# Ordering of the output-projection and ternary-weight preparation inside the tail of the layer-1 attention pipeline

A Trainium2 kernel in raw Bass, reviewed for correctness before it was run.

## The reference

~~~python
import numpy as np
import jax
import jax.numpy as jnp
def _softmax(x, axis=-1):
    return jax.nn.softmax(x, axis=axis)
def _gelu(x):
    return jax.nn.gelu(x, approximate=True)
def _silu(x):
    return jax.nn.silu(x)
def _sigmoid(x):
    return jax.nn.sigmoid(x)
def _layernorm(x, axis=-1, eps=1e-05):
    m = jnp.mean(x, axis=axis, keepdims=True)
    v = jnp.var(x, axis=axis, keepdims=True)
    return (x - m) / jnp.sqrt(v + eps)
def _scatter_add(tgt, idx, src, axis=0):
    return tgt.at[idx].add(src)
def _segment_sum(src, seg, n):
    return jax.ops.segment_sum(src, seg, n)
kernel_name = 'mk_xattn_ffn_d2_seqx_r4_e722a4'
def setup_inputs(seed: int=0):
    np.random.seed(seed)
    _w = jnp.asarray
    def _rec_inputs():
        import jax
        import jax.numpy as jnp
        _rk = jax.random.key(seed)
        x = 7.22e-05 + 1 * jax.random.normal(jax.random.fold_in(_rk, 1), (4, 512, 512), jnp.float32)
        _lenS = 512 - jax.random.randint(jax.random.fold_in(_rk, 7), (4,), 0, max(1, 512 // 4) + 1, jnp.int32)
        _lenS2 = 512 - jax.random.randint(jax.random.fold_in(_rk, 8), (4,), 0, max(1, 512 // 4) + 1, jnp.int32)
        _ctx_1024P = jax.random.normal(jax.random.fold_in(_rk, 11), (4, 16, 256), jnp.float32)
        _ctx_1024c = jax.random.dirichlet(jax.random.fold_in(_rk, 511), 0.3 * jnp.ones((16,), jnp.float32), (4, 512))
        _ctx_1024t = jnp.einsum('bsk,bkd->bsd', _ctx_1024c, _ctx_1024P)
        _ctx_1024t = _ctx_1024t * jax.lax.rsqrt(jnp.mean(jnp.square(_ctx_1024t)) + 1e-12) * 0.953939
        ctx_1024 = 2.81802e-05 + 1.00001 * (_ctx_1024t + 0.3 * jax.random.normal(jax.random.fold_in(_rk, 611), (4, 512, 256), jnp.float32))
        fside_BxSx2_0 = jax.random.uniform(jax.random.fold_in(_rk, 12), (4, 512, 2), jnp.float32, 0.0, 0.999707)
        return (x, ctx_1024, fside_BxSx2_0)
    x, ctx_1024, fside_BxSx2_0 = _rec_inputs()
    def _L0_xattn_setup():
        import jax, jax.numpy as jnp
        import numpy as np
        key = jax.random.key(seed)
        ks = jax.random.split(key, 6)
        B, L, N, C, D = (8, 128, 512, 256, 128)
        return {'teacher_logits': jax.random.normal(ks[0], (B, L, N), dtype=jnp.float32), 'teacher_features': jax.random.normal(ks[1], (B, N, C), dtype=jnp.float32), 'Wq': jax.random.normal(ks[2], (D, C), dtype=jnp.float32) * (1.0 / np.sqrt(C)), 'bq': jnp.zeros((D,), dtype=jnp.float32), 'Wk': jax.random.normal(ks[3], (D, C), dtype=jnp.float32) * (1.0 / np.sqrt(C)), 'bk': jnp.zeros((D,), dtype=jnp.float32)}
    _L0_xattn_all = _L0_xattn_setup()
    _L0_xattn_in = {k: v for k, v in _L0_xattn_all.items() if k in ('Wq', 'bq', 'Wk', 'bk')}
    del _L0_xattn_all
    def _L0_ffn_setup():
        import jax, jax.numpy as jnp
        import numpy as np
        B, S, D, DFF = (4, 1024, 512, 2048)
        CAPACITY_FACTOR = 0.5
        K = int(CAPACITY_FACTOR * S)
        key = jax.random.key(seed)
        ks = jax.random.split(key, 5)
        hidden_states = jax.random.normal(ks[0], (B, S, D), dtype=jnp.float32)
        router_weight = jax.random.normal(ks[1], (D,), dtype=jnp.float32) * 0.02
        router_bias = jnp.zeros((1,), dtype=jnp.float32)
        w1 = jax.random.normal(ks[2], (D, DFF), dtype=jnp.float32) * (1.0 / np.sqrt(D))
        b1 = jnp.zeros((DFF,), dtype=jnp.float32)
        w2 = jax.random.normal(ks[3], (DFF, D), dtype=jnp.float32) * (1.0 / np.sqrt(DFF))
        b2 = jnp.zeros((D,), dtype=jnp.float32)
        return {'hidden_states': hidden_states, 'router_weight': router_weight, 'router_bias': router_bias, 'w1': w1, 'b1': b1, 'w2': w2, 'b2': b2}
    _L0_ffn_all = _L0_ffn_setup()
    _L0_ffn_in = {k: v for k, v in _L0_ffn_all.items() if k in ('router_weight', 'router_bias', 'w1', 'b1', 'w2', 'b2')}
    del _L0_ffn_all
    def _L1_xattn_setup():
        import jax, jax.numpy as jnp
        import numpy as np
        DIM = 512
        CTX_DIM = 256
        N_HEADS = 32
        HEAD_DIM = DIM // N_HEADS
        POS_DIM = 2
        B, N, CTXN = (2, 512, 512)
        ROPE_BASE = 10000.0
        def apply_axial_rope(x, pos):
            b, n, h, d = x.shape
            p = pos.shape[-1]
            dpa = d // p
            half = dpa // 2
            freqs = ROPE_BASE ** (-jnp.arange(half, dtype=x.dtype) / half)
            ang = pos[..., :, None] * freqs
            cos = jnp.cos(ang)[:, :, None, :, :]
            sin = jnp.sin(ang)[:, :, None, :, :]
            xr = x.reshape(b, n, h, p, half, 2)
            x1, x2 = (xr[..., 0], xr[..., 1])
            out = jnp.stack([x1 * cos - x2 * sin, x1 * sin + x2 * cos], axis=-1)
            return out.reshape(b, n, h, d)
        key = jax.random.key(seed)
        ks = jax.random.split(key, 8)
        x = jax.random.normal(ks[0], (B, N, DIM), jnp.float32)
        ctx = jax.random.normal(ks[1], (B, CTXN, CTX_DIM), jnp.float32)
        pos_map = jax.random.uniform(ks[2], (B, N, POS_DIM), jnp.float32)
        ctx_pos_map = jax.random.uniform(ks[3], (B, CTXN, POS_DIM), jnp.float32)
        Wq = jax.random.normal(ks[4], (DIM, DIM), jnp.float32) / np.sqrt(DIM)
        Wkv = jax.random.normal(ks[5], (CTX_DIM, 2 * DIM), jnp.float32) / np.sqrt(CTX_DIM)
        Wout = jax.random.normal(ks[6], (DIM, DIM), jnp.float32) / np.sqrt(DIM)
        bout = jnp.zeros((DIM,), jnp.float32)
        return {'x': x, 'ctx': ctx, 'pos_map': pos_map, 'ctx_pos_map': ctx_pos_map, 'Wq': Wq, 'Wkv': Wkv, 'Wout': Wout, 'bout': bout}
    _L1_xattn_all = _L1_xattn_setup()
    _L1_xattn_in = {k: v for k, v in _L1_xattn_all.items() if k in ('Wq', 'Wkv', 'Wout', 'bout')}
    del _L1_xattn_all
    def _L1_ffn_setup():
        import jax, jax.numpy as jnp
        import numpy as np
        B, S, D_IN, D_OUT = (4, 512, 512, 512)
        EPS = 1e-10
        key = jax.random.key(seed)
        kx, kw, kb = jax.random.split(key, 3)
        x = jax.random.normal(kx, (B, S, D_IN), dtype=jnp.float32)
        weight = jax.random.normal(kw, (D_OUT, D_IN), dtype=jnp.float32) * 0.02
        bias = jax.random.normal(kb, (D_OUT,), dtype=jnp.float32) * 0.02
        return {'x': x, 'weight': weight, 'bias': bias}
    _L1_ffn_all = _L1_ffn_setup()
    _L1_ffn_in = {k: v for k, v in _L1_ffn_all.items() if k in ('weight', 'bias')}
    del _L1_ffn_all
    return {'x': x, 'ctx_1024': ctx_1024, 'fside_BxSx2_0': fside_BxSx2_0, 'L0_xattn_Wq': _L0_xattn_in['Wq'], 'L0_xattn_bq': _L0_xattn_in['bq'], 'L0_xattn_Wk': _L0_xattn_in['Wk'], 'L0_xattn_bk': _L0_xattn_in['bk'], 'L0_ffn_router_weight': _L0_ffn_in['router_weight'], 'L0_ffn_router_bias': _L0_ffn_in['router_bias'], 'L0_ffn_w1': _L0_ffn_in['w1'], 'L0_ffn_b1': _L0_ffn_in['b1'], 'L0_ffn_w2': _L0_ffn_in['w2'], 'L0_ffn_b2': _L0_ffn_in['b2'], 'L1_xattn_Wq': _L1_xattn_in['Wq'], 'L1_xattn_Wkv': _L1_xattn_in['Wkv'], 'L1_xattn_Wout': _L1_xattn_in['Wout'], 'L1_xattn_bout': _L1_xattn_in['bout'], 'L1_ffn_weight': _L1_ffn_in['weight'], 'L1_ffn_bias': _L1_ffn_in['bias']}
def reference(x, ctx_1024, fside_BxSx2_0, L0_xattn_Wq, L0_xattn_bq, L0_xattn_Wk, L0_xattn_bk, L0_ffn_router_weight, L0_ffn_router_bias, L0_ffn_w1, L0_ffn_b1, L0_ffn_w2, L0_ffn_b2, L1_xattn_Wq, L1_xattn_Wkv, L1_xattn_Wout, L1_xattn_bout, L1_ffn_weight, L1_ffn_bias):
    import jax
    import jax.numpy as jnp
    def _L0_xattn_ref(teacher_logits, teacher_features, Wq, bq, Wk, bk):
        import jax, jax.numpy as jnp
        import numpy as np
        query = jnp.einsum('bnc,dc->bnd', teacher_features, Wq) + bq
        key = jnp.einsum('bnc,dc->bnd', teacher_features, Wk) + bk
        energy = jnp.einsum('bnd,bmd->bnm', query, key)
        attention = jax.nn.softmax(energy, axis=-1)
        x_m = jnp.einsum('bln,bmn->blm', teacher_logits, attention)
        return x_m
    def _L0_ffn_ref(hidden_states, router_weight, router_bias, w1, b1, w2, b2):
        import jax, jax.numpy as jnp
        import numpy as np
        B, S, D, DFF = (4, 1024, 512, 2048)
        CAPACITY_FACTOR = 0.5
        K = int(CAPACITY_FACTOR * S)
        b, s, d = hidden_states.shape
        scores = jnp.einsum('bsd,d->bs', hidden_states, router_weight) + router_bias[0]
        top_scores, indices = jax.lax.top_k(scores, K)
        weights = jax.nn.sigmoid(top_scores)
        selected = jnp.take_along_axis(hidden_states, indices[:, :, None], axis=1)
        h = jax.nn.gelu(jnp.einsum('bkd,df->bkf', selected, w1) + b1)
        processed = jnp.einsum('bkf,fd->bkd', h, w2) + b2
        weighted = processed * weights[:, :, None]
        flat = hidden_states.reshape(b * s, d)
        flat_idx = (indices + jnp.arange(b)[:, None] * s).reshape(-1)
        out = flat.at[flat_idx].add(weighted.reshape(b * K, d))
        return out.reshape(b, s, d)
    def _L1_xattn_ref(x, ctx, pos_map, ctx_pos_map, Wq, Wkv, Wout, bout):
        import jax, jax.numpy as jnp
        import numpy as np
        DIM = 512
        CTX_DIM = 256
        N_HEADS = 32
        HEAD_DIM = DIM // N_HEADS
        POS_DIM = 2
        B, N, CTXN = (2, 512, 512)
        ROPE_BASE = 10000.0
        def apply_axial_rope(x, pos):
            b, n, h, d = x.shape
            p = pos.shape[-1]
            dpa = d // p
            half = dpa // 2
            freqs = ROPE_BASE ** (-jnp.arange(half, dtype=x.dtype) / half)
            ang = pos[..., :, None] * freqs
            cos = jnp.cos(ang)[:, :, None, :, :]
            sin = jnp.sin(ang)[:, :, None, :, :]
            xr = x.reshape(b, n, h, p, half, 2)
            x1, x2 = (xr[..., 0], xr[..., 1])
            out = jnp.stack([x1 * cos - x2 * sin, x1 * sin + x2 * cos], axis=-1)
            return out.reshape(b, n, h, d)
        b, n, _ = x.shape
        ctx_n = ctx.shape[1]
        q = (x @ Wq).reshape(b, n, N_HEADS, HEAD_DIM)
        k, v = jnp.split(ctx @ Wkv, 2, axis=-1)
        k = k.reshape(b, ctx_n, N_HEADS, HEAD_DIM)
        v = v.reshape(b, ctx_n, N_HEADS, HEAD_DIM)
        q = apply_axial_rope(q, pos_map)
        k = apply_axial_rope(k, ctx_pos_map)
        scale = 1.0 / np.sqrt(HEAD_DIM).astype(np.float32)
        logits = jnp.einsum('bqhd,bkhd->bhqk', q, k) * scale
        w = jax.nn.softmax(logits, axis=-1)
        attn = jnp.einsum('bhqk,bkhd->bqhd', w, v)
        attn = attn.reshape(b, n, N_HEADS * HEAD_DIM)
        return attn @ Wout + bout
    def _L1_ffn_ref(x, weight, bias):
        import jax, jax.numpy as jnp
        import numpy as np
        B, S, D_IN, D_OUT = (4, 512, 512, 512)
        EPS = 1e-10
        scale = jnp.mean(jnp.abs(weight))
        w_t = jnp.clip(jnp.round(weight / (scale + EPS)), -1.0, 1.0)
        w_ste = weight + jax.lax.stop_gradient(w_t * scale - weight)
        return jnp.einsum('bsi,oi->bso', x, w_ste) + bias
    x = x + _L0_xattn_ref(_layernorm(x, axis=-1), ctx_1024, L0_xattn_Wq, L0_xattn_bq, L0_xattn_Wk, L0_xattn_bk)
    x = x + _L0_ffn_ref(_layernorm(x, axis=-1), L0_ffn_router_weight, L0_ffn_router_bias, L0_ffn_w1, L0_ffn_b1, L0_ffn_w2, L0_ffn_b2)
    x = x + _L1_xattn_ref(_layernorm(x, axis=-1), ctx_1024, fside_BxSx2_0, fside_BxSx2_0, L1_xattn_Wq, L1_xattn_Wkv, L1_xattn_Wout, L1_xattn_bout)
    x = x + _L1_ffn_ref(_layernorm(x, axis=-1), L1_ffn_weight, L1_ffn_bias)
    return x
_drawn_inputs = setup_inputs
def setup_inputs(seed=0):
    import zlib
    import numpy as np
    out = dict(_drawn_inputs(seed))
    spreads = {'L0_xattn_bq': (0.0, 0.1),
     'L0_xattn_bk': (0.0, 0.8),
     'L0_ffn_b1': (0.0, 0.547),
     'L0_ffn_b2': (0.0, 0.38),
     'L1_xattn_bout': (0.0, 0.1)}
    factors = {'fside_BxSx2_0': 4.19, 'L1_ffn_bias': 6.75}
    for name, (base, spread) in spreads.items():
        noise = np.random.default_rng([zlib.crc32(name.encode()), seed]).standard_normal(out[name].shape)
        drawn = base * np.exp(spread * noise) if base else spread * noise
        out[name] = jnp.asarray(drawn.astype(out[name].dtype))
    for name, factor in factors.items():
        out[name] = (out[name] * factor).astype(out[name].dtype)
    return out
~~~

## The kernel before

This version deadlocked:

~~~text
DeadlockException: Deadlock detected!
simulate(): machine quiescent with 18 timeline(s) still parked — deadlock:
  core 0 I-2526: parked on SemWait { wait: SyncWait { sync_type: semaphore, id: 166, ant_name: Some("tn_sum"), wait_mode: sem_ge_imm, wait_value: Some(1), wait_reg: None }, receive_overhead_ns: 12 }
  core 0 I-253: parked on SemWait { wait: SyncWait { sync_type: semaphore, id: 150, ant_name: Some("v_free"), wait_mode: sem_ge_imm, wait_value: Some(573), wait_reg: None }, receive_overhead_ns: 0 }
  core 0 I-3674: parked on SemWait { wait: SyncWait { sync_type: semaphore, id: 153, ant_name: Some("lt_ready"), wait_mode: sem_ge_imm, wait_value: Some(241), wait_reg: None }, receive_overhead_ns: 4 }
  core 0 I-5590: parked on SemWait { wait: SyncWait { sync_type: semaphore, id: 162, ant_name: Some("cw_ld"), wait_mode: sem_ge_imm, wait_value: Some(32), wait_reg: None }, receive_overhead_ns: 7 }
  core 0 I-5591: parked on DeviceAcquire { device: Engine { engine: DVE, component: WAIT_STAGE }, role: OTHER, parts: DeviceParts { mask: 65535, mode: 0 } }
  core 0 I-5593: parked on DeviceAcquire { device: Engine { engine: DVE, component: WAIT_STAGE }, role: OTHER, parts: DeviceParts { mask: 65535, mode: 0 } }
  core 0 I-5595: parked on DeviceAcquire { device: Engine { engine: DVE, component: WAIT_STAGE }, role: OTHER, parts: DeviceParts { mask: 65535, mode: 0 } }
[cut]
~~~

Parts that the change does not touch are left out, as marked.

~~~python
from contextlib import ExitStack
import concourse.bass as bass
import concourse.mybir as mybir
import numpy as np
F32 = mybir.dt.float32
F32R = mybir.dt.float32r
ACT = mybir.ActivationFunctionType
ALU = mybir.AluOpType
AX = mybir.AxisListType
P = 128
B, S, D = 4, 512, 512
C = 256
DQK = 128
DFF = 2048
H, HD = 32, 16
NT = S // P
KF = D // P
KC = C // P
FB = DFF // 512
W = 512
LN_EPS = 1e-5
TERNARY_EPS = 1e-10
ROPE_BASE = 10000.0
HALF = 4
QUADS = H // 4
PAIRS = 2
ROW_MAX = 48
RING = 4
NQ = B * QUADS
A_PER = 18
A_RING = 3
E_BANK = 4
def attention_step(s):
    order = []
    for slot in range(8):
# ... lines 36 to 46 left out
        if slot == 5:
            order.append(("O", s - 1, 0))
    return [e for e in order if 0 <= e[1] < NQ]
V_NUMBER = {}
for _s in range(-3, NQ + 1):
    for _e in attention_step(_s):
        if _e[0] in ("M", "R", "O"):
            V_NUMBER[_e] = len(V_NUMBER)
C2_HEAD = range(-3, 1)
C2_BODY = 4
C2_LOOPS = (NQ - 4) // C2_BODY
C2_TAIL = range(1 + C2_BODY * C2_LOOPS, NQ + 1)
V_PER = 18 * C2_BODY
def build(nc, t):
    with ExitStack() as ctx:
        def sb(name, shape, dt=F32, stack=ctx):
            return stack.enter_context(nc.sbuf_tensor(name, shape, dt))
        def sem(name):
            return ctx.enter_context(nc.semaphore(name))
        banks = ctx.enter_context(nc.psum_tensor("banks", [P, 8, W], F32))
# ... lines 67 to 119 left out
        ab.close()
        qr = sb("qr", [P, NQ, NT, 64])
        kr_stack = ExitStack()
        kr = sb("kr", [P, NQ, NT, 64], F32, kr_stack)
        even_place = ExitStack()
        sb("even_place", [P, 4, KF, 512], F32, even_place)
        vr_stack = ExitStack()
        vr = sb("vr", [P, NQ, NT, 64], F32, vr_stack)
        wqh, wql = even[0], even[1]
        wkvh, wkvl = (w[:].rearrange("p k n -> p (k n)").rearrange("p (k n) -> p k n", k=KC) for w in even[2:])
# ... lines 130 to 157 left out
        tern = sb("tern", [P, KF, D], F32R)
        wraw = sb("wraw", [P, KF, D])
        boutb = sb("bout_sb", [P, D])
        biasb = sb("bias_sb", [P, D])
# ... lines 162 to 186 left out
        ot_init = sem("ot_init")
        cw_ld, cw_hi, cw_lo, ld_cb = sem("cw_ld"), sem("cw_hi"), sem("cw_lo"), sem("ld_cb")
        tn_sum, tn_all, tn_scale, tn_done = (sem("tn_" + n) for n in ("sum", "all", "scale", "done"))
        at_copy, o_ready, o_free, o_hi = sem("at_copy"), sem("o_ready"), sem("o_free"), sem("o_hi")
# ... lines 191 to 197 left out
        STARTED = (f1_gelu, f2_free, g_lo, g_hi, q_free, q_ready, rope_done, dt_lo, ln_xn)
        N_CONST = 10
# ... lines 200 to 205 left out
        A_HEAD = 10
        HI_HEAD, HI_PER = 10, 14
# ... lines 208 to 220 left out
        def _(sp):
            for counted in STARTED:
                sp.sem_inc(counted, 1)
            for j, name in enumerate(("l0_wq", "l0_wk")):
                sp.dma_start(wqk[:, j], t[name].rearrange("(k p) d -> p k d", p=P)).then_inc(ld_const, 16)
            for dst, name in ((bqk, "bqk"), (ident, "ident"), (minus_half, "minus_half"), (b1, "b1"), (rb, "rb"),
                              (rw, "rw"), (b2, "b2"), (pos, "pos")):
                sp.dma_start(dst[:], t[name]).then_inc(ld_const, 16)
            for b in range(B):
                if b:
                    sp.wait_ge(ct_lo, b)
                sp.dma_start(ct[:], t["ctx"][b].rearrange("(k p) n -> p k n", p=P)).then_inc(ld_ct, 16)
                sp.dma_start(x[:, NT * b:NT * (b + 1), :], t["x"][b].rearrange("(i p) d -> p i d", p=P)).then_inc(ld_x, 16)
                sp.wait_ge(ld_x, 16 * (b + 1))
            sp.wait_ge(x_b2, NT * B)
            sp.wait_ge(a_ready, a_first(B - 1) + 8)
            def wait_slot(n):
                if n >= 4:
                    sp.wait_ge(w_hi, 2 * (n - 3))
                    sp.wait_ge(w_lo, 2 * (n - 3))
            for n in range(FB * 4):
                fb, c = divmod(n, 4)
                wait_slot(n)
                sp.dma_start(wst[:, c, 0], t["w1"][c * P:(c + 1) * P, fb * 512:(fb + 1) * 512]).then_inc(w_ld, 16)
                sp.dma_start(wst[:, c, 1], t["w2"][(4 * fb + c) * P:(4 * fb + c + 1) * P, :]).then_inc(w_ld, 16)
                sp.wait_ge(w_ld, 32 * (n + 1))
            for n in range(FB * 4, FB * 4 + 4):
                c = n % 4
                wait_slot(n)
                sp.dma_start(wst[:, c, 0], t["l1_wq"][c * P:(c + 1) * P, :]).then_inc(w_ld, 16)
                k, half = divmod(c, 2)
                sp.dma_start(wst[:, c, 1], t["l1_wkv"][k * P:(k + 1) * P, half * 512:(half + 1) * 512]).then_inc(w_ld, 16)
                sp.wait_ge(w_ld, 32 * (n + 1))
            sp.wait_ge(f2_free, 1 + 4 * B * FB)
            sp.wait_ge(w_lo, 2 * 4 * (FB + 1))
            with sp.Fori(0, B) as b:
                sp.wait_ge(dt_lo, 1 + b)
                sp.dma_start(dt_[:], t["ctx"][b].rearrange("(k p) n -> p k n", p=P)).then_inc(dt_ld, 16)
            def max_rows(it, q):
                sp.wait_ge(v_free, V_NUMBER["R", q, 0] + 1 + (V_PER * it if it is not None else 0))
                for pr in range(PAIRS):
                    for hp in range(2):
                        row = 4 * pr + 2 * hp
                        sp.dma_start(f32(qst[64 * hp + ROW_MAX:64 * hp + ROW_MAX + 2, q % RING, pr, :]),
                                     mrow[row:row + 2, q % 2, :]).then_inc(mx_dma, 16)
            sp.wait_ge(q_ready, 1 + 16 * B)
            for s in C2_HEAD:
                for kind, q, _ in attention_step(s):
                    if kind == "R":
                        max_rows(None, q)
            with sp.Fori(0, C2_LOOPS) as it:
                for j in range(C2_BODY):
                    max_rows(it, 2 + j)
            sp.wait_ge(stg_done, NQ)
            for n, name in enumerate(("l1_wout", "l1_wt")):
                if n:
                    sp.wait_ge(cw_hi, 1)
                    sp.wait_ge(cw_lo, 1)
                sp.dma_start(wraw[:], t[name].rearrange("(k p) n -> p k n", p=P)).then_inc(cw_ld, 16)
                if n == 0:
                    for s in C2_TAIL:
                        for kind, q, _ in attention_step(s):
                            if kind == "R":
                                max_rows(None, q)
            sp.wait_ge(va_done, NQ)
            sp.wait_ge(v_free, len(V_NUMBER))
            sp.dma_start(boutb[:], t["bout"]).then_inc(ld_cb, 16)
            sp.dma_start(biasb[:], t["bias"]).then_inc(ld_cb, 16)
            for b in range(B):
                sp.wait_ge(o_free, back_first(b) + 8 if b < B - 1 else 16 * B)
                sp.dma_start(t["out"][b].rearrange("(i p) d -> p i d", p=P), x[:, b * NT:(b + 1) * NT, :]).then_inc(st_out, 16)
            sp.wait_ge(st_out, 16 * B)
        @block.tensor
        def _(pe):
            def transposes(dst_bank, src, rows=P):
                for i in range(NT):
                    last = pe.transpose(dst_bank[0:rows, i * P:(i + 1) * P], src(i), ident[:])
                return last
            def product(dst, terms):
                for n, (a_, b_) in enumerate(terms):
                    last = pe.matmul(dst, a_, b_, start=(n == 0), stop=(n == len(terms) - 1))
                return last
            pe.wait_ge(ld_const, 16 * N_CONST)
            pe.wait_ge(wqk_lo, 1)
            pe.wait_ge(wqk_hi, 1)
            def a_bank(n0, n):
                first = n0 + n - A_RING + 1
                if not isinstance(first, int) or first > 0:
                    pe.wait_ge(a_free, first)
                return bank[a_slot(n0, n)]
            def qk_energy(b, n0, n):
                pe.wait_ge(ct_hi, b + 1)
                pe.wait_ge(ct_lo, b + 1)
                for j in range(2):
                    product(a_bank(n0, n + j), [m for k in range(KC) for m in three(
                        wqkh[:, j, k, :], wqkl[:, j, k, :], cth[:, k, :], ctl[:, k, :])]).then_inc(a_ready, 1)
                pe.wait_ge(a_free, n0 + n + 2)
                for i in range(NT):
                    rows = slice(i * P, (i + 1) * P)
                    if not isinstance(b, int):
                        pe.wait_ge(e_exp, NT * b)
                    product(bank[E_BANK + i], three(qh[:, rows], ql[:, rows], kh[:], kl[:])).then_inc(e_ready, 1)
            def transposed(src, ready, value, n0, n):
                pe.wait_ge(ready, value)
                for k in range(KF):
                    transposes(a_bank(n0, n + k), lambda i: src[:, i, k * P:(k + 1) * P]).then_inc(a_ready, 1)
            def ln_att(n0):
                pe.wait_ge(a_free, n0)
                for i in range(NT):
                    rows = slice(i * P, (i + 1) * P)
                    product(a_bank(n0, i), [m for k in range(NT) for m in three(
                        xth[:, k, rows], xtl[:, k, rows], atth[:, k, :], attl[:, k, :])]).then_inc(a_ready, 1)
# ... lines 333 to 347 left out
            for fb in range(FB):
# ... lines 349 to 351 left out
                with pe.Fori(0, B) as b:
# ... lines 353 to 361 left out
                    for f in range(4):
                        pe.wait_ge(g_hi, 1 + 4 * it + f + 1)
                        pe.wait_ge(g_lo, 1 + 4 * it + f + 1)
                        for i in range(NT):
                            rows = slice(i * P, (i + 1) * P)
                            terms = three(gh[:, f, rows], gl[:, f, rows], w2h[par][:, f, :], w2l[par][:, f, :])
                            for n, (a_, b_) in enumerate(terms):
                                last = pe.matmul(bank[4 + i], a_, b_, start=(f == 0 and n == 0),
                                                 stop=(f == 3 and n == 2))
# ... lines 371 to 375 left out
            with pe.Fori(0, B) as b:
# ... lines 377 to 391 left out
                for i in range(NT):
                    rows = slice(i * P, (i + 1) * P)
                    product(q_bank(12 + i), [m for k in range(KF) for m in three(
                        yth[:, k, rows], ytl[:, k, rows], wqh[:, k, :], wql[:, k, :])]).then_inc(q_ready, 1)
            def event(it, kind, q, n):
                def wait(sem_, first, per):
                    if it is not None:
# ... lines 399 to 401 left out
                def v_bank():
                    number = V_NUMBER[kind, q, n]
                    wait(v_free, number - 1, V_PER)
                    return bank[6 + number % 2]
                ring = q % RING
                if kind == "S":
                    pr, what = divmod(n, 2)
                    if n == 0:
                        wait(stg_done, q + 1, C2_BODY)
                    wait(s_done, 4 * q + n, 4 * C2_BODY)
                    transposes(bank[5], lambda i: stg[:, q % 2, what, i, 2 * pr:2 * pr + 2, :].rearrange(
                        "p h r -> p (h r)")).then_inc(s_ready, 1)
                elif kind == "M":
                    i, h = divmod(n, 4)
                    if n == 0:
                        wait(s_done, 4 * (q + 1), 4 * C2_BODY)
                    r = 64 * (h % 2)
                    pe.matmul(v_bank(), qst[r:r + 64, ring, h // 2, i * P:(i + 1) * P],
                              kst[r:r + 64, ring, h // 2, :], start=True, stop=True).then_inc(v_ready, 1)
                elif kind == "R":
                    wait(nm_lo, q + 1, C2_BODY)
                    transposes(v_bank(), lambda i: nms[:, i].rearrange("p h s -> p (h s)"), rows=8).then_inc(v_ready, 1)
                elif kind == "QK":
                    kt, pr = divmod(n, 2)
                    gi = 8 * q + n
                    if n == 0:
                        wait(mx_dma, 64 * (q + 1), 64 * C2_BODY)
                    wait(exp_done, gi - 1, 8 * C2_BODY)
                    for hp in range(2):
                        r = 64 * hp
                        last = pe.matmul(bank[2 * (gi % 2) + hp], kst[r:r + 64, ring, pr, kt * P:(kt + 1) * P],
                                         qst[r:r + 64, ring, pr, :], start=True, stop=True)
                    last.then_inc(lt_ready, 1)
                elif kind == "AV":
                    if n == 0:
                        wait(ot_done, q, C2_BODY)
                        wait(va_done, q + 1, C2_BODY)
                    wait(exp_done, 8 * q + 2 * n + 2, 8 * C2_BODY)
                    for h in range(4):
                        gi = 8 * q + 2 * n + h // 2
                        last = pe.matmul(bank[4][32 * h:32 * h + HD + 1, :], va[:, q % 2, n, h, :],
                                         wt[:, gi % 4, h % 2, :], start=(n == 0), stop=(n == NT - 1))
                    last.then_inc(av_done, 1)
                else:
                    wait(ot_done, q + 1, C2_BODY)
                    transposes(v_bank(), lambda i: ots[:, i * P:(i + 1) * P]).then_inc(v_ready, 1)
            pe.wait_ge(q_free, 1 + 16 * B)
            pe.wait_ge(ot_init, 1)
            for s in C2_HEAD:
                for ev in attention_step(s):
                    event(None, *ev)
            with pe.Fori(0, C2_LOOPS) as it:
                for j in range(C2_BODY):
                    for ev in attention_step(1 + j):
                        event(it, *ev)
            for s in C2_TAIL:
                if s == C2_TAIL[1]:
                    pe.wait_ge(tn_sum, 1)
                    pe.wait_ge(s_done, 4 * NQ)
                    pe.wait_ge(ones_set, 1)
                    pe.matmul(bank[5][:, 0:2], ones, scl[:, 0:2], start=True, stop=True).then_inc(tn_all, 1)
                for ev in attention_step(s):
                    event(None, *ev)
            pe.wait_ge(cw_hi, 2)
            pe.wait_ge(cw_lo, 1)
            pe.wait_ge(exp_done, 8 * NQ)
            pe.wait_ge(ot_done, NQ)
            pe.wait_ge(v_free, len(V_NUMBER))
            def o_bank(n0, n):
                first = n0 + n - 7
                if not isinstance(first, int) or first > 0:
                    pe.wait_ge(o_free, first)
                return bank[n]
            def front(b, n0):
                pe.wait_ge(at_copy, NT * (b + 1))
                for k in range(KF):
                    transposes(o_bank(n0, k), lambda i: atok[:, i, k * P:(k + 1) * P]).then_inc(o_ready, 1)
                pe.wait_ge(o_free, n0 + 4)
                for i in range(NT):
                    rows = slice(i * P, (i + 1) * P)
                    product(o_bank(n0, 4 + i), [m for k in range(KF) for m in three(
                        ath[:, k, rows], atl[:, k, rows], woh[:, k, :], wol[:, k, :])]).then_inc(o_ready, 1)
            def back(b, n0):
                pe.wait_ge(ln_xn, 1 + NT * (3 * B + b + 1))
                for k in range(KF):
                    transposes(o_bank(n0, k), lambda i: ftok[:, i, k * P:(k + 1) * P]).then_inc(o_ready, 1)
                pe.wait_ge(o_free, n0 + 4)
                for i in range(NT):
                    rows = slice(i * P, (i + 1) * P)
                    product(o_bank(n0, 4 + i), [m for k in range(KF) for m in (
                        (fth[:, k, rows], tern[:, k, :]), (ftl[:, k, rows], tern[:, k, :]))]).then_inc(o_ready, 1)
            front(0, 0)
            with pe.Fori(1, B) as b:
                front(b, front_first(b))
                back(b - 1, back_first(b - 1))
            back(B - 1, 16 * B - 8)
        @block.scalar
        def _(act):
            act.wait_ge(ld_const, 16 * N_CONST)
            act.activation(wqkh[:], wqk[:], ACT.Copy).then_inc(wqk_hi, 1)
            def split_ct(b):
                act.wait_ge(ld_ct, 16 * (b + 1))
                act.activation(cth[:], ct[:], ACT.Copy).then_inc(ct_hi, 1)
            def a_group(n0, n):
                act.wait_ge(a_ready, n0 + n + 1)
                return bank[a_slot(n0, n)]
            def softmax(b, n0, n):
                for j, dst in enumerate((qh, kh)):
                    act.activation(dst[:], a_group(n0, n + j), ACT.Identity, bias=bqk[:, j:j + 1]).then_inc(a_hi, 1)
                for i in range(NT):
# ... lines 512 to 554 left out
            with act.Fori(0, B) as b:
# ... lines 556 to 558 left out
                for k in range(KF):
                    act.wait_ge(q_ready, 1 + 16 * b + 9 + k)
                    act.activation(yth[:, k, :], bank[k], ACT.Copy).then_inc(q_hi, 1)
            def event(it, kind, q, n):
                def wait(sem_, first, per):
                    if it is not None:
                        act.wait_ge(sem_, first + per * it)
                    elif first > 0:
                        act.wait_ge(sem_, first)
                if kind == "S":
                    pr, what = divmod(n, 2)
                    wait(lt_ready, 8 * (q - RING + 1), 8 * C2_BODY)
                    wait(s_ready, 4 * q + n + 1, 4 * C2_BODY)
                    act.activation((qst, kst)[what][:, q % RING, pr, :], bank[5], ACT.Copy).then_inc(s_done, 1)
                elif kind == "QK":
                    gi = 8 * q + n
                    wait(lt_ready, gi + 1, 8 * C2_BODY)
                    wait(av_done, (gi - 4) // 2 + 1, 4 * C2_BODY)
                    two = 2 * (gi % 2)
                    act.activation(wt[:, gi % 4, :, :], banks[:, two:two + 2, :], ACT.Exp,
                                   scale=float(HD) ** -0.5).then_inc(exp_done, 1)
                elif kind == "AV" and n == NT - 1:
                    wait(av_done, 4 * (q + 1), 4 * C2_BODY)
                    if q > 0:
# ... lines 583 to 587 left out
            for s in C2_HEAD:
                for ev in attention_step(s):
                    event(None, *ev)
            with act.Fori(0, C2_LOOPS) as it:
                for j in range(C2_BODY):
                    for ev in attention_step(1 + j):
                        event(it, *ev)
            for s in C2_TAIL:
                for ev in attention_step(s):
                    event(None, *ev)
            def hi_o(dst, n0):
# ... lines 599 to 607 left out
        def _(dve):
# ... lines 609 to 628 left out
            def low_qk(n0, n, h0, h):
                for j, (dst, dst_hi) in enumerate(((ql, qh), (kl, kh))):
                    dve.wait_ge(a_hi, h0 + h + j + 1)
                    dve.scalar_tensor_tensor(dst[:], a_bank(n0, n + j), bqk[:, j:j + 1], f32(dst_hi[:]),
# ... lines 633 to 719 left out
            dve.tensor_scalar(turns[:], turns[:], magic, None, ALU.subtract).then_inc(tab, 1)
            for n, c in enumerate((c1, c2, c3)):
                dve.wait_ge(tab, 4 + n)
                dve.scalar_tensor_tensor(both, turns[:], -c, both, ALU.mult, ALU.add).then_inc(tab, 1)
# ... lines 724 to 728 left out
            def split_hi(fb, c):
                dve.wait_ge(w_ld, 32 * (4 * fb + c + 1))
                for j, dst in enumerate((w1h, w2h)):
                    dve.tensor_copy(dst[fb % 2][:, bass.ds(c, 1), :], wst[:, bass.ds(c, 1), j, :]).then_inc(w_hi, 1)
            for c in range(4):
# ... lines 734 to 778 left out
                    ln_statistics(2 * B + 1 + b, b + 1)
                    ln_apply(2 * B + 1 + b, b + 1, tok)
                rotate(b, 12, qr, NT)
            with dve.Fori(0, B - 1) as b:
                c1_batch(b, True)
            c1_batch(B - 1, False)
            dve.wait_ge(q_ready, 1 + 16 * B)
            dve.wait_ge(q_free, 1 + 16 * B)
            dve.memset(bank[4], 0.0).then_inc(ot_init, 1)
            def event(it, kind, q, n):
                def wait(sem_, first, per):
                    if it is not None:
                        dve.wait_ge(sem_, first + per * it)
                    elif first > 0:
                        dve.wait_ge(sem_, first)
                if kind not in ("M", "R", "O"):
                    return
                number = V_NUMBER[kind, q, n]
                wait(v_ready, number + 1, V_PER)
                src = bank[6 + number % 2]
                if kind == "M":
                    i, h = divmod(n, 4)
                    dve.tensor_reduce(nmx[:, q % 2, i, h:h + 1], src, AX.X, ALU.max, negate=True).then_inc(v_free, 1)
                    if n == 15:
                        wait(v_free, number + 1, V_PER)
                        dve.tensor_copy(r32(nms[:, :, :, 0]), nmx[:, q % 2]).then_inc(nm_hi, 1)
                        wait(nm_hi, q + 1, C2_BODY)
                        dve.tensor_tensor(nms[:, :, :, 1], nmx[:, q % 2], nms[:, :, :, 0], ALU.subtract).then_inc(nm_lo, 1)
                elif kind == "R":
                    dve.tensor_copy(mrow[:, q % 2, :], src[0:8, :]).then_inc(v_free, 1)
                else:
                    o = src.rearrange("p (i h r) -> p i h r", i=NT, h=4)
                    dve.reciprocal(rinv[:, q % 2], o[:, :, :, HD]).then_inc(o_rinv, 1)
                    wait(o_rinv, q + 1, C2_BODY)
                    dst = qr[:, q, :, :] if it is None else qr[:, bass.ds(q + C2_BODY * it, 1), :, :].rearrange(
                        "p o i n -> p (o i) n")
                    dve.tensor_tensor(dst.rearrange("p i (h d) -> p i h d", h=4), o[:, :, :, 0:HD],
                                      rinv[:, q % 2].unsqueeze(3).to_broadcast([P, NT, 4, HD]), ALU.mult).then_inc(v_free, 1)
            for s in C2_HEAD:
                for ev in attention_step(s):
                    event(None, *ev)
            with dve.Fori(0, C2_LOOPS) as it:
                for j in range(C2_BODY):
                    for ev in attention_step(1 + j):
                        event(it, *ev)
            wlin = wraw[:].rearrange("p k n -> p (k n)")
            tlin = tern[:].rearrange("p k n -> p (k n)")
            for s in C2_TAIL:
                if s == C2_TAIL[0]:
                    dve.wait_ge(cw_ld, 16)
                    dve.tensor_copy(woh[:].rearrange("p k n -> p (k n)"), wlin).then_inc(cw_hi, 1)
                if s == C2_TAIL[1]:
                    dve.wait_ge(cw_ld, 32)
                    dve.memset(scl[:, 1:2], 0.0)
                    dve.tensor_reduce(scl[:, 0:1], wlin, AX.X, ALU.add, apply_absolute_value=True).then_inc(tn_sum, 1)
                if s == C2_TAIL[2]:
                    dve.wait_ge(tn_all, 1)
                    dve.tensor_scalar(scl[:, 2:3], bank[5][:, 0:1], 1.0 / (D * D), TERNARY_EPS, ALU.mult, ALU.add)
                    dve.tensor_scalar(scl[:, 3:4], bank[5][:, 0:1], -1.0 / (D * D), None, ALU.mult).then_inc(tn_scale, 1)
                    dve.wait_ge(tn_scale, 1)
                    dve.tensor_scalar(scl[:, 0:1], scl[:, 2:3], 0.5, None, ALU.mult)
                    dve.tensor_scalar(scl[:, 1:2], scl[:, 2:3], -0.5, None, ALU.mult).then_inc(tn_done, 1)
                    dve.wait_ge(tn_done, 1)
                    dve.tensor_scalar(tlin, wlin, scl[:, 0:1], None, ALU.is_gt).then_inc(tn_done, 1)
                    dve.wait_ge(tn_done, 2)
                    dve.scalar_tensor_tensor(tlin, wlin, scl[:, 1:2], f32(tlin), ALU.is_lt, ALU.subtract).then_inc(cw_hi, 1)
                for ev in attention_step(s):
                    event(None, *ev)
            def low_o(dst, dst_hi, n0, h):
                for k in range(KF):
                    dve.wait_ge(o_hi, h + k + 1)
                    dve.tensor_tensor(dst[:, k, :], bank[k], f32(dst_hi[:, k, :]), ALU.subtract).then_inc(o_free, 1)
            def front(b, n0):
                low_o(atl, ath, n0, n0 // 2 if isinstance(n0, int) else 8 * b - 4)
                for i in range(NT):
                    dve.wait_ge(bo_done, NT * b + i + 1)
                    dve.wait_ge(o_ready, n0 + 4 + i + 1)
                    dve.tensor_tensor(tile_of(b, i), bank[4 + i], tile_of(b, i), ALU.add).then_inc(o_free, 1)
            def normed(b, n0):
                if isinstance(b, int):
                    dve.wait_ge(o_free, n0 + 8)
                else:
                    wait_apart(dve, o_free, n0 + 8)
                ln_statistics(3 * B + b, b)
                ln_apply(3 * B + b, b, ftok)
            def back(b, n0, h):
                low_o(ftl, fth, n0, h)
                for i in range(NT):
                    dve.wait_ge(x_bias, NT * b + i + 1)
                    dve.wait_ge(o_ready, n0 + 4 + i + 1)
                    dve.scalar_tensor_tensor(tile_of(b, i), bank[4 + i], scl[:, 3:4], tile_of(b, i),
                                             ALU.mult, ALU.add).then_inc(o_free, 1)
            front(0, 0)
            normed(0, 0)
            with dve.Fori(1, B) as b:
                front(b, front_first(b))
                back(b - 1, back_first(b - 1), 8 * b)
                normed(b, front_first(b))
            back(B - 1, 16 * B - 8, 8 * B - 4)
        @block.gpsimd
        def _(pool):
            def rstd_of(n):
                if isinstance(n, int):
                    pool.wait_ge(ln_agg, NT * (n + 1))
# ... lines 883 to 913 left out
            def split_lo(fb, c):
                if isinstance(c, int):
                    pool.wait_ge(w_hi, 2 * (4 * fb + c + 1))
                else:
                    wait_apart(pool, w_hi, 2 * (4 * fb + c + 1))
                for j, (dst, hi_) in enumerate(((w1l, w1h), (w2l, w2h))):
                    pool.tensor_tensor(dst[fb % 2][:, bass.ds(c, 1), :], wst[:, bass.ds(c, 1), j, :],
                                       f32(hi_[fb % 2][:, bass.ds(c, 1), :]), ALU.subtract).then_inc(w_lo, 1)
# ... lines 922 to 949 left out
            with pool.Fori(0, B - 1) as b:
                c1_batch(b, True)
            c1_batch(B - 1, False)
            pool.wait_ge(q_ready, 1 + 16 * B)
            pool.wait_ge(q_free, 1 + 16 * B)
            pool.wait_ge(rope_done, 1 + 2 * NT * B)
            pool.memset(ones, 1.0).then_inc(ones_set, 1)
            pool.memset(va[:].rearrange("p r i h d -> p (r i h d)"), 1.0).then_inc(stg_zero, 1)
            for par in range(2):
                pool.memset(stg[:, par, 0, :, :, ROW_MAX:64], 0.0)
                pool.memset(stg[:, par, 1, :, :, ROW_MAX:ROW_MAX + 2], 1.0)
                last = pool.memset(stg[:, par, 1, :, :, ROW_MAX + 2:64], 0.0)
            last.then_inc(stg_zero, 1)
            def stage(it, q):
                def wait(sem_, first, per):
                    if it is not None:
                        wait_apart(pool, sem_, first + per * it)
                    elif first > 0:
                        pool.wait_ge(sem_, first)
                def quad(m):
                    return m[:, q, :, :] if it is None else m[:, bass.ds(q + C2_BODY * it, 1), :, :].rearrange(
                        "p o i n -> p (o i) n")
                wait(s_ready, 4 * (q - 1), 4 * C2_BODY)
                for what, src, lo_at, hi_at in ((0, qr, 1, 2), (1, kr, 2, 1)):
                    sv = stg[:, q % 2, what].rearrange("p i h (j d) -> p i h j d", j=4)
                    src_q = quad(src).rearrange("p i (h d) -> p i h d", h=4)
                    pool.tensor_copy(r32(sv[:, :, :, 0, :]), src_q).then_inc(stg_hi, 1)
                    wait(stg_hi, 2 * q + what + 1, 2 * C2_BODY)
                    pool.tensor_copy(sv[:, :, :, hi_at, :], sv[:, :, :, 0, :])
                    last = pool.tensor_tensor(sv[:, :, :, lo_at, :], src_q, sv[:, :, :, 0, :], ALU.subtract)
                last.then_inc(stg_done, 1)
            def values(it, q):
                if it is not None:
                    wait_apart(pool, av_done, 4 * (q - 1) + 4 * C2_BODY * it)
                elif q >= 2:
                    pool.wait_ge(av_done, 4 * (q - 1))
                src = vr[:, q, :, :] if it is None else vr[:, bass.ds(q + C2_BODY * it, 1), :, :].rearrange(
                    "p o i n -> p (o i) n")
                pool.tensor_copy(va[:, q % 2, :, :, 0:HD], src.rearrange("p i (h d) -> p i h d", h=4)).then_inc(va_done, 1)
            pool.wait_ge(stg_zero, 2)
            for q in range(4):
                stage(None, q)
                if q < 2:
                    values(None, q)
            with pool.Fori(0, C2_LOOPS) as it:
                for j in range(C2_BODY):
                    stage(it, 4 + j)
                    values(it, 2 + j)
            pool.wait_ge(cw_hi, 1)
            pool.tensor_tensor(wol[:].rearrange("p k n -> p (k n)"), wraw[:].rearrange("p k n -> p (k n)"),
                               f32(woh[:].rearrange("p k n -> p (k n)")), ALU.subtract).then_inc(cw_lo, 1)
            for q in range(NQ - 2, NQ):
                values(None, q)
            def copy_att(b):
                for i in range(NT):
                    src = qr[:, bass.ds(QUADS * b, QUADS), i, :]
                    pool.tensor_copy(atok[:, i, :].rearrange("p (q n) -> p q n", q=QUADS), src).then_inc(at_copy, 1)
                for i in range(NT):
                    pool.tensor_tensor(tile_of(b, i), tile_of(b, i), boutb[:], ALU.add).then_inc(bo_done, 1)
            def add_bias(b):
                for i in range(NT):
                    if isinstance(b, int):
                        pool.wait_ge(ln_xn, 1 + NT * (3 * B + b) + i + 1)
                    else:
                        wait_apart(pool, ln_xn, 1 + NT * (3 * B + b) + i + 1)
                    pool.tensor_tensor(tile_of(b, i), tile_of(b, i), biasb[:], ALU.add).then_inc(x_bias, 1)
            pool.wait_ge(v_free, len(V_NUMBER))
            pool.wait_ge(ld_cb, 32)
            copy_att(0)
            pool.wait_ge(o_ready, KF)
            copy_att(1)
            rstd_of(3 * B)
            with pool.Fori(1, B - 1) as b:
                add_bias(b - 1)
                wait_apart(pool, o_ready, front_first(b) + KF)
                copy_att(b + 1)
                rstd_of(3 * B + b)
            add_bias(B - 2)
            rstd_of(4 * B - 1)
            add_bias(B - 1)
def layouts(np_, v):
    c = np_.ascontiguousarray
    def over(a):
        return c(np_.broadcast_to(a.reshape(1, -1), (P, a.size)))
    return {
        "x": c(v["x"]),
        "ctx": c(v["ctx_1024"].transpose(0, 2, 1)),
        "pos": c(v["fside_BxSx2_0"].reshape(B * NT, P, 2).transpose(1, 0, 2)),
        "l0_wq": c(v["L0_xattn_Wq"].T),
        "l0_wk": c(v["L0_xattn_Wk"].T),
        "bqk": c(np_.stack([v["L0_xattn_bq"], v["L0_xattn_bk"]], axis=1)),
        "rw": over(v["L0_ffn_router_weight"]),
        "rb": over(v["L0_ffn_router_bias"]),
        "w1": c(v["L0_ffn_w1"]),
        "b1": c(v["L0_ffn_b1"].reshape(DFF // P, P).T),
        "w2": c(v["L0_ffn_w2"]),
        "b2": over(v["L0_ffn_b2"]),
        "l1_wq": c(v["L1_xattn_Wq"]),
        "l1_wkv": c(v["L1_xattn_Wkv"]),
        "l1_wout": c(v["L1_xattn_Wout"]),
        "bout": over(v["L1_xattn_bout"]),
        "l1_wt": c(v["L1_ffn_weight"].T),
        "bias": over(v["L1_ffn_bias"]),
        "ident": np_.eye(P, dtype=np_.float32),
        "minus_half": np_.full((P, NT), -0.5, np_.float32),
    }
def kernel(**inputs):
# ... lines 1057 to 1060 left out
    t = {k: nc.dram_tensor("in_" + k, a.shape, mybir.dt.from_np(a.dtype), kind="ExternalInput").ap() for k, a in arrays.items()}
    t["out"] = nc.dram_tensor("out", (B, S, D), F32, kind="ExternalOutput").ap()
# ... lines 1063 to 1066 left out
~~~

## The change

While the last four attention steps drain, the kernel loads `l1_wout`, splits it into `woh` and `wol`, then reuses `wraw` for `l1_wt` and builds the ternary matrix and its scale. The change moves each part of this work one tail step later on the vector and tensor engines. The `l1_wt` load can then follow the last row-max copies on the sync queue without holding up the step that produces those rows. Pool now fills the values of quad 30 before it computes `wol`.

~~~diff
--- before.py
+++ after.py
@@ -271,18 +271,16 @@
             with sp.Fori(0, C2_LOOPS) as it:
                 for j in range(C2_BODY):
                     max_rows(it, 2 + j)
             sp.wait_ge(stg_done, NQ)
-            for n, name in enumerate(("l1_wout", "l1_wt")):
-                if n:
-                    sp.wait_ge(cw_hi, 1)
-                    sp.wait_ge(cw_lo, 1)
-                sp.dma_start(wraw[:], t[name].rearrange("(k p) n -> p k n", p=P)).then_inc(cw_ld, 16)
-                if n == 0:
-                    for s in C2_TAIL:
-                        for kind, q, _ in attention_step(s):
-                            if kind == "R":
-                                max_rows(None, q)
+            sp.dma_start(wraw[:], t["l1_wout"].rearrange("(k p) n -> p k n", p=P)).then_inc(cw_ld, 16)
+            for s in C2_TAIL:
+                for kind, q, _ in attention_step(s):
+                    if kind == "R":
+                        max_rows(None, q)
+            sp.wait_ge(cw_hi, 1)
+            sp.wait_ge(cw_lo, 1)
+            sp.dma_start(wraw[:], t["l1_wt"].rearrange("(k p) n -> p k n", p=P)).then_inc(cw_ld, 16)
             sp.wait_ge(va_done, NQ)
             sp.wait_ge(v_free, len(V_NUMBER))
             sp.dma_start(boutb[:], t["bout"]).then_inc(ld_cb, 16)
             sp.dma_start(biasb[:], t["bias"]).then_inc(ld_cb, 16)
@@ -454,9 +452,9 @@
                 for j in range(C2_BODY):
                     for ev in attention_step(1 + j):
                         event(it, *ev)
             for s in C2_TAIL:
-                if s == C2_TAIL[1]:
+                if s == C2_TAIL[2]:
                     pe.wait_ge(tn_sum, 1)
                     pe.wait_ge(s_done, 4 * NQ)
                     pe.wait_ge(ones_set, 1)
                     pe.matmul(bank[5][:, 0:2], ones, scl[:, 0:2], start=True, stop=True).then_inc(tn_all, 1)
@@ -823,16 +821,16 @@
                         event(it, *ev)
             wlin = wraw[:].rearrange("p k n -> p (k n)")
             tlin = tern[:].rearrange("p k n -> p (k n)")
             for s in C2_TAIL:
-                if s == C2_TAIL[0]:
+                if s == C2_TAIL[1]:
                     dve.wait_ge(cw_ld, 16)
                     dve.tensor_copy(woh[:].rearrange("p k n -> p (k n)"), wlin).then_inc(cw_hi, 1)
-                if s == C2_TAIL[1]:
+                if s == C2_TAIL[2]:
                     dve.wait_ge(cw_ld, 32)
                     dve.memset(scl[:, 1:2], 0.0)
                     dve.tensor_reduce(scl[:, 0:1], wlin, AX.X, ALU.add, apply_absolute_value=True).then_inc(tn_sum, 1)
-                if s == C2_TAIL[2]:
+                if s == C2_TAIL[3]:
                     dve.wait_ge(tn_all, 1)
                     dve.tensor_scalar(scl[:, 2:3], bank[5][:, 0:1], 1.0 / (D * D), TERNARY_EPS, ALU.mult, ALU.add)
                     dve.tensor_scalar(scl[:, 3:4], bank[5][:, 0:1], -1.0 / (D * D), None, ALU.mult).then_inc(tn_scale, 1)
                     dve.wait_ge(tn_scale, 1)
@@ -994,13 +992,13 @@
             with pool.Fori(0, C2_LOOPS) as it:
                 for j in range(C2_BODY):
                     stage(it, 4 + j)
                     values(it, 2 + j)
+            values(None, NQ - 2)
             pool.wait_ge(cw_hi, 1)
             pool.tensor_tensor(wol[:].rearrange("p k n -> p (k n)"), wraw[:].rearrange("p k n -> p (k n)"),
                                f32(woh[:].rearrange("p k n -> p (k n)")), ALU.subtract).then_inc(cw_lo, 1)
-            for q in range(NQ - 2, NQ):
-                values(None, q)
+            values(None, NQ - 1)
             def copy_att(b):
                 for i in range(NT):
                     src = qr[:, bass.ds(QUADS * b, QUADS), i, :]
                     pool.tensor_copy(atok[:, i, :].rearrange("p (q n) -> p q n", q=QUADS), src).then_inc(at_copy, 1)
~~~

## The check

The check is the build for the chip, then a run in the instruction-level simulator with its race detector on. The run must end, and the outputs must be finite and agree with the reference within bounds. The ways it can end:

A. it passes
B. a data race: two accesses to the same memory (SBUF, PSUM or DRAM) that nothing orders, a PSUM bank conflict among them
C. a semaphore race: a wait that different increments can meet, or an increment or clear that is not ordered with a wait and can change what the wait sees
D. deadlock or hang: instructions wait on each other for ever, whether the build finds the cycle, the simulator stops, or the run times out
E. NaN or inf turns up in an output or on the way
F. wrong values: finite, but they differ from the reference by more than the check allows
G. a read of memory that was never written or still holds another tile's data, or an access out of bounds
H. the build refuses the kernel: no space, an operand or instruction that the hardware rules do not allow, or a check of the builder such as low-precision accumulation
I. the chip stops the program with an error

## The review, before the run

**Steps.** `NQ` = 32 and `C2_LOOPS` = 7, so the body covers s = 1..28 and `C2_TAIL` is 29, 30, 31, 32. `C2_TAIL[3]` therefore exists. `max_rows(it, 2 + j)` shows that R runs for quad s+1, so the tail has R30 (s=29) and R31 (s=30). The old report fits: SP was parked at `v_free` 573, which is R31. DVE was parked at `cw_ld` 32 at the top of that same step, and PE at `tn_sum`.

**Deadlock, the first risk.** The new chain, link by link:
- SP sends `l1_wout` after `stg_done` 32. The last `stage` is in Pool's loop and needs only `s_ready` 120, so `cw_ld` reaches 16 without any tail step.
- DVE runs s=29 (including R30 and O28) with no weight wait. At s=30 it waits for `cw_ld` 16, writes `woh` and raises `cw_hi` to 1, then evacuates R31 and O29.
- Pool runs `values(None, NQ - 2)`, which needs `av_done` 116 (quad 28 finished). It then waits for `cw_hi` 1, writes `wol` and raises `cw_lo`. `values(None, NQ - 1)` needs 120 (quad 29).
- PE needs `va_done` 31 for AV of quad 30, and this now comes before Pool's `cw_hi` wait. It needs 32 only for quad 31, at s=31 or later.
- SP gets `v_free` 573 from DVE at s=30, then `cw_hi` and `cw_lo`, and sends `l1_wt`.
- DVE at s=31 waits for `cw_ld` 32, whose causes all lie in s ≤ 30. PE at s=31 waits for `tn_sum`, raised before any s=31 event on DVE.
- DVE at s=32 waits for `tn_all`, which PE raises at the top of s=31. No link points forward.

**`wraw`.** It is overwritten by `l1_wt` only after `cw_hi` ≥ 1 (DVE read) and `cw_lo` ≥ 1 (Pool read). The first load waits for `stg_done`, which protects `kr` if the weights reuse its space. Moving the `woh` and `tern` writes later cannot weaken that.

**Semaphore counts.**
- `cw_ld` gets 16 twice, and the second DMA is issued only after DVE passed the first wait, so neither wait can be met by the wrong DMA.
- `cw_hi` gets two increments, and PE waits for 2.
- `tn_done` gets 1 then 2, each awaited in turn.
- `mx_dma` gets 64 per quad; the wait for quad 31 is 2048, the total.
- `ld_cb` 32 covers both of its loads.

**PSUM bank 5.** S events own it. PE waits for `s_done` 128 before the ones matmul. DVE reads it after `tn_all`. The output phase reuses it only after `cw_hi` 2, which follows those reads. Banks 0–3, 4 and 6–7 are covered by `exp_done`, `ot_done` and `v_free`.

**`scl`.** Columns 0 and 1 are written before `tn_sum`. They are overwritten with the thresholds only after `tn_all`, so PE's read is over. Column 3 is ready before `back`.

**`va` ring.** Quad 30 reuses the slot of 28 (116 = 4·29) and quad 31 that of 29 (120 = 4·30).

**Numerics.** `tern` becomes (w < −t) − (w > t), the negated ternary. `back` multiplies by −mean, so the sign is right. The threshold 0.5·(mean + eps) matches round and clip. Operands and dtypes are unchanged, and the previous build reached the simulator.

**Output phase.** `o_free` gains 8 per front and per back, 64 in all, matching `16 * B`. Pool refills `atok` only after `o_ready` shows the transposes done. `boutb` and `biasb` load after `va_done` 32 and all of `v_free`.

**Least trust.** The placement of `woh`, `wol`, `tern`, `boutb` and `biasb` over retired buffers is in lines not shown. The deadlocked run never reached the output phase. Four 8 KiB weight tiles fit `kr`'s 32 KiB exactly. The waits look designed for that layout.

Chances: A 0.74, B 0.08, C 0.04, D 0.05, E 0.01, F 0.04, G 0.02, H 0.01, I 0.01.

Forecast: A.

## The result

The version passed the check.

## Why

**The earlier deadlock.** `V_NUMBER` holds 18 events for each of 32 quads, 576 in all. SP was parked at `v_free` 573. With R31 as event 572, the only later ones are O29, O30 and O31.
- **SP order:** the first `wraw` load, `max_rows` for R30 and R31, the waits on `cw_hi` and `cw_lo`, then the second load.
- **DVE order in the old tail:** `dve.wait_ge(cw_ld, 32)` at `C2_TAIL[1]` (s = 30), then that step's events, R31 among them.

DVE therefore waited for a load that SP would issue only after R31, and SP waited for DVE to evacuate R31. PE, parked on `tn_sum`, was a consequence.

**What removes the cycle.** The SP part of the diff only unrolls a two-trip loop; its instruction order is the same. The decisive move is on DVE: the wait for `cw_ld` 32 now stands at `C2_TAIL[2]` (s = 31), after R31 and O29. SP's causes for the second load are `v_free` 573, `cw_hi` 1 and `cw_lo` 1. DVE raises `cw_hi` at the top of s = 30. Pool raises `cw_lo` after `cw_hi` and after `av_done` 116, that is, quad 28.

**PE had to move too.** Left at `C2_TAIL[1]`, `pe.wait_ge(tn_sum, 1)` would stand before PE's s = 30 events. DVE would raise `tn_sum` only at s = 31, after evacuating R31 and O29, which PE writes in s = 30. That is a new cycle (not run).

**Bank 5.** The ones matmul waits for `s_done` 128. The M events of quad 31 wait for that same value and precede R31 in s = 30, so all S events are issued before PE reaches s = 31. DVE reads the bank after `tn_all`. The output phase writes it only after `pe.wait_ge(cw_hi, 2)`, and the second `cw_hi` comes from the final `tern` write, after those reads.

**`wraw`.** The second load follows DVE's read (`cw_hi` 1) and Pool's read (`cw_lo` 1). Dropping the `cw_lo` wait would let `l1_wt` overwrite what Pool is subtracting from (not run).

**Moves that do not decide it.**
- In the old run DVE had already passed `cw_ld` 16 at s = 29, so moving the `woh` copy was not needed for progress.
- `tn_all` left at `C2_TAIL[2]` would have stalled DVE there, but PE could still answer (not run).
- The old Pool order would, by the printed lines, only have delayed AV of quad 30. ACT was parked at `lt_ready` 241, the first QK of quad 30, so that AV cannot precede PE's s = 30, while `cw_hi` needs only DVE's top of s = 30 (not run).

**Not settled.** No run separates the moves. The order inside `attention_step` is only partly recoverable from the counts. Where the weight tiles lie is not visible in the printed lines. Only the passing run vouches for that and for the output phase, which the old run did not reach.

## On a chip

The pass leaves open real DMA completion timing. The Trainium skill's page "DMA: Bandwidth & Descriptors" says that early engine completions of a later DMA can fill the count of an earlier one on a shared semaphore, and `mx_dma` is shared by all quads. Whether two quads' row copies can be in flight when PE tests `64 * (q + 1)` depends on the order inside `attention_step`, and no chip run is shown.

## The review in hindsight

The forecast was right. The deciding step was to read the old report as R31 on SP against `cw_ld` 32 on DVE, and then to walk the new chain with step numbers: "DVE at s=31 waits for `cw_ld` 32, whose causes all lie in s ≤ 30."

The check that PE's wait moved together with DVE's `tn_sum` closed another possible cycle. The `wraw`, `scl`, bank 5 and `va` counts hold as written.

One gap is real but harmless. The review did not say that the instruction order on SP is unchanged, nor sort the moves that break the cycle from those that only shift work. It presents Pool's earlier `values(None, NQ - 2)` as a link of the chain, while the printed waits suggest progress without it.

## What to carry to other kernels

When work is interleaved into a software pipeline, write down for each engine, in its own program order, which pipeline events stand before and after each new wait. A wait placed ahead of an event deadlocks if the awaited engine must see that event first; here one step later was enough. When such a wait moves on one engine, check every partner wait in the handshake, and compare the instruction order rather than the text of the diff to find which move does the work.
